# A change to a kernel

A Trainium2 kernel in raw Bass. Each change is traced through the code before it is run; then its result is given, and at the end why.

## The inputs

From the reference program:

~~~python
kernel_name = 'mk_conv_preact_d2_conv_nchw384_r4_25cd39'
_drawn_inputs = setup_inputs
def setup_inputs(seed: int=0):
    np.random.seed(seed)
    _w = jnp.asarray
    def _rec_inputs():
        import jax
        import jax.numpy as jnp
        _gk = jax.random.key(seed)
        x = -0.0002221 + 1 * jax.random.normal(jax.random.fold_in(_gk, 1), (16, 96, 16, 16), jnp.float32)
        return x
    x = _rec_inputs()
    def _L0_conv_setup():
        import jax, jax.numpy as jnp
        import numpy as np
        from jax import lax
        NUM_HEADS = 8
        EPS = 1e-12
        def _l2norm(t):
            n = jnp.sqrt(jnp.sum(t * t, axis=-1, keepdims=True))
            return t / jnp.maximum(n, EPS)
        key = jax.random.key(seed)
        k1, k2, k3, k4 = jax.random.split(key, 4)
        b, c, h, w = (16, 96, 16, 16)
        x = jax.random.normal(k1, (b, c, h, w), dtype=jnp.float32)
        w_qkv = jax.random.normal(k2, (3 * c, c), dtype=jnp.float32) * (1.0 / np.sqrt(c))
        w_dw = jax.random.normal(k3, (3 * c, 1, 3, 3), dtype=jnp.float32) * (1.0 / 3.0)
        w_proj = jax.random.normal(k4, (c, c), dtype=jnp.float32) * (1.0 / np.sqrt(c))
        temperature = jnp.ones((1, NUM_HEADS, 1, 1), dtype=jnp.float32)
        return {'x': x, 'w_qkv': w_qkv, 'w_dw': w_dw, 'w_proj': w_proj, 'temperature': temperature}
    _L0_conv_all = _L0_conv_setup()
    _L0_conv_in = {k: v for k, v in _L0_conv_all.items() if k in ('w_qkv', 'w_dw', 'w_proj', 'temperature')}
    del _L0_conv_all
    def _L1_conv_setup():
        import jax, jax.numpy as jnp
        import numpy as np
        B, C, H, W = (32, 96, 28, 28)
        E, HID, K = (4, 96, 2)
        key = jax.random.key(seed)
        ks = jax.random.split(key, 5)
        x = jax.random.normal(ks[0], (B, C, H, W), jnp.float32)
        gate_w = jax.random.normal(ks[1], (C, E), jnp.float32) * 0.02
        gate_b = jnp.zeros((E,), jnp.float32)
        w1 = jax.random.normal(ks[2], (E, HID, C), jnp.float32) * 0.02
        b1 = jnp.zeros((E, HID), jnp.float32)
        w2 = jax.random.normal(ks[3], (E, C, HID), jnp.float32) * 0.02
        b2 = jnp.zeros((E, C), jnp.float32)
        return {'x': x, 'gate_w': gate_w, 'gate_b': gate_b, 'w1': w1, 'b1': b1, 'w2': w2, 'b2': b2}
    _L1_conv_all = _L1_conv_setup()
    _L1_conv_in = {k: v for k, v in _L1_conv_all.items() if k in ('gate_w', 'gate_b', 'w1', 'b1', 'w2', 'b2')}
    del _L1_conv_all
    return {'x': x, 'L0_conv_w_qkv': _L0_conv_in['w_qkv'], 'L0_conv_w_dw': _L0_conv_in['w_dw'], 'L0_conv_w_proj': _L0_conv_in['w_proj'], 'L0_conv_temperature': _L0_conv_in['temperature'], 'L1_conv_gate_w': _L1_conv_in['gate_w'], 'L1_conv_gate_b': _L1_conv_in['gate_b'], 'L1_conv_w1': _L1_conv_in['w1'], 'L1_conv_b1': _L1_conv_in['b1'], 'L1_conv_w2': _L1_conv_in['w2'], 'L1_conv_b2': _L1_conv_in['b2']}
def setup_inputs(seed=0):
    import zlib
    import numpy as np
    out = dict(_drawn_inputs(seed))
    spreads = {'L0_conv_temperature': (1.0, 0.6),
     'L1_conv_gate_b': (0.0, 0.8),
     'L1_conv_b1': (0.0, 0.335),
     'L1_conv_b2': (0.0, 0.1)}
    factors = {'L1_conv_gate_w': 8.0}
    for name, (base, spread) in spreads.items():
        noise = np.random.default_rng([zlib.crc32(name.encode()), seed]).standard_normal(out[name].shape)
        drawn = base * np.exp(spread * noise) if base else spread * noise
        out[name] = jnp.asarray(drawn.astype(out[name].dtype))
    for name, factor in factors.items():
        out[name] = (out[name] * factor).astype(out[name].dtype)
    return out
~~~

## The kernel

This version passes the check below. Parts that the changes do not touch are left out, as marked.

~~~python
from contextlib import ExitStack
import concourse.bass as bass
from concourse import mybir
ALU = mybir.AluOpType
ACT = mybir.ActivationFunctionType
AX = mybir.AxisListType
F32 = mybir.dt.float32
F16 = mybir.dt.float16
BF16 = mybir.dt.bfloat16
B, C, H, W = 16, 96, 16, 16
HW = H * W
PAIRS = B // 2
T = 2 * HW
TILES = T // 128
TAPS = 9
HEADS = 8
D = C // HEADS
GROUP = C // 32
EXPERTS = 4
ED = EXPERTS * C
MT = ED // 128
QK = 2 * C
GN_EPS = 1e-5
L2_EPS = 1e-12
X_SCALE = 16.0
W_SCALE = 16.0
TINY = 1e-20
TOP_DIFF = 14
URANK = 6
U = 2 * URANK
VP = W + 1
VROWS = 2 * H + 1
PACKS = 6
CONSTS = [("ident", 128), ("avg", C), ("dev", C), ("head", C), ("slot", D), ("tri", 16),
          ("sel", 2), ("part", 3)]
CONST_AT = {}
# ... lines 37 to 40 left out
CONST_W = _at
def build(nc, x, w_qkv, w_dw, w_proj, temperature, gate_w, gate_b, w1, b1, w2, b2, consts, out):
    ctx = ExitStack()
    with ctx:
        def sb(name, shape, dt=F32):
            return ctx.enter_context(nc.sbuf_tensor(name, shape, dt))
        def sem(name):
            return ctx.enter_context(nc.semaphore(name))
        cst = sb("cst", [128, CONST_W])
        def const(name, parts):
            a, b = CONST_AT[name]
            return cst[0:parts, a:b]
# ... lines 53 to 86 left out
        w1_hi = sb("w1_hi", [C, MT, 128], F16)
        w1_lo = sb("w1_lo", [C, MT, 128], F16)
        w2T = sb("w2T", [128, MT, C])
        x_sb = sb("x_sb", [C, PAIRS, T])
        stats = sb("stats", [C, 4, 6])
        mv = sb("mv", [C, 4, 2])
        dev2 = sb("dev2", [C, 4])
# ... lines 94 to 97 left out
        xs = [sb(f"xs{p}", [C, T]) for p in range(2)]
        grid = [3, 2, H + 2, W]
        x_a = [sb(f"x_a{p}", [128, *grid], F16) for p in range(2)]
        x_b = [sb(f"x_b{p}", [128, *grid], F16) for p in range(2)]
        x_c = [sb(f"x_c{p}", [C, *grid[1:]], F16) for p in range(2)]
        x_lo = [sb(f"x_lo{p}", [C, *grid], F16) for p in range(2)]
# ... lines 104 to 123 left out
        mix_sb = sb("mix_sb", [C, 2, C])
# ... lines 125 to 129 left out
        NT = PAIRS * TILES
# ... lines 131 to 168 left out
        bank = [ctx.enter_context(nc.psum_tensor(f"bank{n}", [128, 512], F32)) for n in range(8)]
# ... lines 170 to 172 left out
        small_ps = bank[4]
# ... lines 174 to 176 left out
        MEAN, DEVI, VAR, MIX, LOGIT = 0, 4, 8, 16, 16 + QK
        SQ, RK = QK, QK + 4
# ... lines 179 to 181 left out
        in_x = [sem(f"in_x{i}") for i in range(2)]
        in_rest = sem("in_rest")
        ones_set = sem("ones_set")
        pads_set = sem("pads_set")
# ... lines 186 to 194 left out
        temp_ready = sem("temp_ready")
        late_T = sem("late_T")
        late_set = sem("late_set")
        stats_done = sem("stats_done")
        mv_ready = sem("mv_ready")
        mean_ready = sem("mean_ready")
        dev_ready = sem("dev_ready")
# ... lines 202 to 207 left out
        hi_mid = sem("hi_mid")
        hi_ready = sem("hi_ready")
        lo_mid = sem("lo_mid")
        lo_right = sem("lo_right")
        lo_left = sem("lo_left")
        packed = [sem(f"packed{p}") for p in range(2)]
        w_packed = sem("w_packed")
        w1_step = sem("w1_step")
# ... lines 216 to 219 left out
        tile_done = sem("tile_done")
# ... lines 221 to 232 left out
        mix_done = sem("mix_done")
        mix_ready = sem("mix_ready")
        out_done = sem("out_done")
        x1_done = sem("x1_done")
# ... lines 237 to 263 left out
        def wait(eng, s, value):
            if not isinstance(value, int) or value > 0:
                eng.wait_ge(s, value)
        def wait_apart(eng, s, value):
            wait(eng, s, value)
            if not isinstance(value, int):
                eng.sem_inc(passed, 1)
        def pair_packed(pair, parity):
            return 8 * PACKS * (pair - parity) + 16 * PACKS
        def inner(t, dx):
            return t[0:C, dx, :, 1:H + 1, :]
        def window(t, half, dy):
            r = 8 * half + dy
            return t[:, r:r + 8, :].rearrange("c h w -> c (h w)")
        def turns(eng, turn):
            def short(i):
                turn(i, i % 2, i + 1 < PAIRS, 0 <= i < PAIRS, 0 <= i - 1 < PAIRS, 0 <= i - 2 < PAIRS,
                     0 <= i - 3 < PAIRS - 1)
            for i in range(-1, 3):
                short(i)
            with eng.Fori(1, 3) as k:
                turn(2 * k + 1, 1, True, True, True, True, True)
                turn(2 * k + 2, 0, True, True, True, True, True)
            for i in range(7, PAIRS + 2):
                short(i)
        def v_window(dy, dx):
            at = (1 + dy) * VP + 1 + dx
            return v_grid[:, at:at + VROWS * VP].rearrange("c (r w) -> c r w", w=VP)[:, :, 0:W]
        block = ctx.enter_context(nc.Block())
        @block.sync
        def _(eng):
            def load(i, landed):
                eng.dma_start(x_sb[:, i, :].rearrange("c (b t) -> c b t", b=2), x_dram[i]).then_inc(landed, 16)
            def pack(i, par):
                wait_apart(eng, hi_ready, i + 1)
                wait_apart(eng, tile_done, 4 * (i - 1))
                eng.dma_start(x_b[par][0:C], x_a[par][0:C]).then_inc(packed[par], 16)
                wait_apart(eng, lo_left, i + 1)
                wait_apart(eng, lo_right, i + 1)
                eng.dma_start(x_a[par][C:128], x_lo[par][0:32]).then_inc(packed[par], 16)
                eng.dma_start(x_b[par][C:128], x_lo[par][32:64]).then_inc(packed[par], 16)
                for dx in range(3):
                    eng.dma_start(x_c[par][32 * dx:32 * dx + 32], x_lo[par][64:C, dx]).then_inc(packed[par], 16)
            load(0, in_x[0])
            eng.dma_start(wdw_all[:, :], w_dw[0:QK].rearrange("o a b c -> (o a b c)").unsqueeze(0)
                          .broadcast_to([C, QK * TAPS])).then_inc(in_dw, 16)
            load(1, in_x[1])
            pack(0, 0)
            eng.wait_ge(wc_hi_set, 3)
            eng.dma_start(w_a[C:128, :, :], w_a[0:32, :, :]).then_inc(w_packed, 16)
            eng.dma_start(w_b[C:128, :, :], w_a[32:64, :, :]).then_inc(w_packed, 16)
            for dx in range(3):
                eng.dma_start(w_c[32 * dx:32 * dx + 32, :, :],
                              w_a[64:C, :, :].rearrange("c (y x) o -> c y x o", y=3)[:, :, dx, :]).then_inc(w_packed, 16)
            for dst, src in ((wproj_sb[:, :], w_proj), (gate_w_sb[:, :], gate_w),
                             (w1_sb[:, :, :], w1.rearrange("e d c -> (e d) c")
                              .rearrange("(m p) c -> p m c", p=128)),
                             (w2_sb[:, :].rearrange("p (e d) -> p e d", e=EXPERTS), w2.rearrange("e o d -> o e d")),
                             (b2_sb[:, :], b2),
                             (gate_b_sb[:, :], gate_b.unsqueeze(0).broadcast_to([128, EXPERTS])),
                             (temp_all[:, :], temperature.rearrange("a h b c -> a (h b c)").broadcast_to([C, HEADS]))):
                eng.dma_start(dst, src).then_inc(in_late, 16)
            eng.dma_start(b1_sb[:, :], b1.rearrange("e d -> (e d)").rearrange("(m p) -> p m", p=128),
                          allow_slow_non_contiguous=True).then_inc(in_late, 16)
            for i in range(2, PAIRS):
                load(i, in_rest)
            pack(1, 1)
            with eng.Fori(1, PAIRS // 2) as k:
                for p in range(2):
                    pack(2 * k + p, p)
            with eng.Fori(0, PAIRS // 2) as k:
                for p in range(2):
                    i = 2 * k + p
                    eng.wait_ge(y_taken, i + 1)
                    eng.dma_start(out_dram[i], out_sb[p][:, :].rearrange("c (b t) -> c b t", b=2))\
                       .then_inc(stored[p], 16)
            for p in range(2):
                eng.wait_ge(stored[p], 16 * PAIRS // 2)
        @block.scalar
        def _(eng):
# ... lines 344 to 347 left out
            def copy_late():
                eng.wait_ge(late_T, 1)
                eng.copy(wprojT[:, :], out_ps[0:C, 0:C])
                eng.copy(w1_hi[:, :, :], hid_ps[1][0:C, 0:ED].rearrange("p (m d) -> p m d", m=MT))
                eng.copy(w2T[:, :, :], hid_ps[2][:, 0:MT * C].rearrange("p (m d) -> p m d", m=MT))\
                   .then_inc(late_set, 1)
            def take_v(i):
                eng.wait_ge(v_ready, i + 1)
                wait(eng, tap_done, 8 * i)
                if isinstance(i, int) and i == 0:
                    eng.wait_ge(pads_set, 1)
                grid = v_grid[:, VP:VP + 2 * (H + 1) * VP].rearrange(
                    "c (b h w) -> c b h w", b=2, w=VP)[:, :, 0:H, 1:W + 1]
                eng.copy(grid, v_ps[0:C, :].rearrange("c (b h w) -> c b h w", b=2, w=W)).then_inc(v_taken, 1)
            def centre_tap(i, par):
                eng.wait_ge(v_taken, i + 1)
                wait(eng, out_done, i - 1)
                if isinstance(i, int) and i == 0:
                    eng.wait_ge(prep, 6)
                eng.activation(v_acc[par][:, :, :], v_window(0, 0), ACT.Copy, scale=v_taps[:, 4:5])\
                   .then_inc(v_init, 1)
            def take_qk(i, b):
                eng.wait_ge(tile_done, TILES * i + 2 * b + 2)
                wait(eng, gram_done, i)
                src = qk_ps[b][:, 0:2 * QK].rearrange("p (t o) -> p t o", t=2)
                eng.copy(qk_sb[:, 2 * b:2 * b + 2, :], src)
                eng.activation(qk_sq[:, 2 * b:2 * b + 2, :], src, ACT.Square).then_inc(qk_taken, 1)
            def relu(m, par):
                for n in range(MT):
                    eng.wait_ge(hid_done, MT * m + n + 1)
                    eng.activation(hidden[:, m, n, :], hid_ps[n][:, :], ACT.Relu,
                                   bias=b1_sb[:, n:n + 1], scale=w1_back[:, n:n + 1]).then_inc(hid_free, 1)
            def turn(i, par, nxt, conv, att, moe, hid):
                q = 1 - par
                if conv:
                    take_v(i)
                eng.wait_ge(mean_ready, i + 2)
                eng.activation(dev2[:, :], small_ps[0:C, DEVI:DEVI + 4], ACT.Square).then_inc(dev_ready, 1)
                if conv:
                    centre_tap(i, par)
                if nxt:
                    eng.wait_ge(norm_done, i + 2)
                    wait(eng, lo_mid, i)
                    for b in range(2):
                        a = eng.activation(xs[q][:, b * HW:(b + 1) * HW], x_sb[:, i + 1, b * HW:(b + 1) * HW],
                                           ACT.Identity, scale=rstd[:, b:b + 1], bias=shift[:, b:b + 1])
                    a.then_inc(xs_ready, 1)
                    eng.wait_ge(xs_ready, i + 2)
                    wait(eng, tile_done, 4 * i)
                    if isinstance(i, int) and i <= 0:
                        eng.wait_ge(pads_set, i + 2)
                    src = xs[q][:, :].rearrange("c (b h w) -> c b h w", b=2, w=W)
                    eng.copy(inner(x_a[q], 1), src).then_inc(hi_mid, 1)
                    eng.copy(inner(x_a[q], 0)[:, :, :, 1:W], src[:, :, :, 0:W - 1])
                    eng.copy(inner(x_a[q], 2)[:, :, :, 0:W - 1], src[:, :, :, 1:W]).then_inc(hi_ready, 1)
                    eng.wait_ge(lo_mid, i + 2)
                    eng.copy(inner(x_lo[q], 2)[:, :, :, 0:W - 1], inner(x_lo[q], 1)[:, :, :, 1:W]).then_inc(lo_left, 1)
                if att:
                    eng.wait_ge(sc_ready, i)
                    eng.activation(sc_exp[:, :, :], sc_in[:, :, :], ACT.Exp).then_inc(exp_ready, 1)
                if conv:
                    take_qk(i, 0)
                if moe:
                    eng.wait_ge(norm_done, i + 2)
                    wait(eng, hid_free, MT * (i - 4) + MT + 3)
                    for b in range(2):
                        a = eng.activation(xn2[par][:, b * HW:(b + 1) * HW], x_sb[:, i - 2, b * HW:(b + 1) * HW],
                                           ACT.Identity, scale=rstd[:, 2 + b:3 + b], bias=shift[:, 2 + b:3 + b])
                    a.then_inc(xn2_ready, 1)
                    eng.wait_ge(xn2_ready, i - 1)
                    eng.copy(xn2_hi[par][:, :], xn2[par][:, :]).then_inc(xn2_hi_ready, 1)
                if att:
                    eng.wait_ge(mix_done, i)
                    wait(eng, out_done, i - 1)
                    eng.copy(mix_sb[:, :, :], small_ps[0:C, MIX:MIX + QK].rearrange("p (b o) -> p b o", b=2))\
                       .then_inc(mix_ready, 1)
                if isinstance(i, int) and i == -1:
                    for g in range(3):
                        eng.wait_ge(wc_full, g + 1)
                        eng.copy(w_a[0:C, 3 * g:3 * g + 3, :], wc[:, 3 * g:3 * g + 3, :]).then_inc(wc_hi_set, 1)
                        if g == 0:
                            eng.copy(wv_hi[:, :], v_ps[0:C, 0:C]).then_inc(wv_set, 1)
                if conv:
                    take_qk(i, 1)
                if isinstance(i, int) and i == 0:
                    copy_late()
                if hid:
                    relu(i - 3, q)
            turns(eng, turn)
            eng.wait_ge(g_step, 2)
            eng.activation(g_exp[:, :, :], g_in[:, :, :], ACT.Exp).then_inc(g_exp_ready, 1)
            relu(PAIRS - 1, 1)
            eng.wait_ge(g_step, TOP_DIFF)
            eng.activation(top_exp[:, :], top_diff[:, :], ACT.Exp).then_inc(top_exp_ready, 1)
            for n in range(4):
# ... lines 443 to 446 left out
        def _(eng):
            eng.memset(mv[:, :, :], 1.0)
            eng.memset(minus_half[:, :], -0.5).then_inc(ones_set, 1)
            for p in range(2):
                for t in (x_a[p], x_lo[p]):
                    for row in (0, H + 1):
                        eng.memset(t[0:C, :, :, row, :], 0.0)
                    eng.memset(inner(t, 0)[:, :, :, 0:1], 0.0)
                    z = eng.memset(inner(t, 2)[:, :, :, W - 1:W], 0.0)
                if p == 0:
                    z = eng.memset(v_grid[:, :], 0.0)
                z.then_inc(pads_set, 1)
            eng.memset(ones[:, :], 1.0).then_inc(ones_set, 1)
            def turn(i, par, nxt, conv, att, moe, hid):
                q = 1 - par
                if att:
                    sq = qk_sq[:, :, :].rearrange("p (b h) o -> p b h o", b=2)
                    wait_apart(eng, qk_taken, 2 * i)
                    eng.tensor_tensor(sq_sum[:, :, :], sq[:, :, 0, :], sq[:, :, 1, :], ALU.add).then_inc(sq_ready, 1)
                eng.wait_ge(eps_ready, i + 2)
                eng.tensor_tensor(rstd[:, :], var_eps[:, :], minus_half[:, :], ALU.pow).then_inc(rstd_ready, 1)
                if att:
                    eng.wait_ge(norm2_ready, i)
                    eng.tensor_tensor(rnorm[:, :], norm2[:, :], minus_half[:, :], ALU.pow).then_inc(rnorm_ready, 1)
                if nxt:
                    wait_apart(eng, lo_mid, i + 2)
                    eng.tensor_copy(inner(x_lo[q], 0)[:, :, :, 1:W], inner(x_lo[q], 1)[:, :, :, 0:W - 1])\
                       .then_inc(lo_right, 1)
                if moe:
                    wait_apart(eng, xn2_hi_ready, i - 1)
                    eng.tensor_tensor(xn2_lo[par][:, :], xn2[par][:, :], xn2_hi[par][:, :], ALU.subtract)\
                       .then_inc(xn2_lo_ready, 1)
            turns(eng, turn)
        @block.tensor
        def _(eng):
            def prepare_qkv():
                eng.wait_ge(prep, 5)
                for s in range(3):
                    to = sc_ps[0:C, s * C:(s + 1) * C] if s < 2 else v_ps[0:C, 0:C]
                    mm = eng.transpose(to, wqkv_scaled[:, s, :], const("ident", C)[:, 0:C])
                mm.then_inc(wT_ready, 1)
            def prepare_late():
                eng.wait_ge(w1_step, 4)
                eng.transpose(out_ps[0:C, 0:C], wproj_sb[:, :], const("ident", C)[:, 0:C])
                for m in range(MT):
                    eng.transpose(hid_ps[1][0:C, m * 128:(m + 1) * 128], w1_scaled[:, m, :], const("ident", 128))
                    mm = eng.transpose(hid_ps[2][:, m * C:(m + 1) * C], w2_sb[:, m * 128:(m + 1) * 128],
                                       const("ident", C)[:, 0:C])
                mm.then_inc(late_T, 1)
            def conv_taps(i, par, n, first, last):
                b, half = n // 2, n % 2
                if half == 0 and first == 0:
                    wait(eng, qk_taken, 2 * i + b - 1)
                ps = qk_ps[b][:, half * QK:(half + 1) * QK]
                for t in range(first, last):
# ... lines 502 to 516 left out
            def norm_means(i):
                eng.wait_ge(mv_ready, i + 2)
                wait(eng, norm_done, i + 1)
                wait(eng, logit_free, i - 1)
                if isinstance(i, int) and i == -1:
                    eng.wait_ge(in_c, 16)
                eng.matmul(small_ps[0:C, MEAN:MEAN + 4], const("avg", C), mv[:, :, 0], start=True, stop=True)
                eng.matmul(small_ps[0:C, DEVI:DEVI + 4], const("dev", C), mv[:, :, 0], start=True, stop=True)\
                   .then_inc(mean_ready, 1)
            def norm_vars(i):
                eng.wait_ge(vd_ready, i + 2)
                eng.matmul(small_ps[0:C, VAR:VAR + 4], const("avg", C), var_dev[:, :], start=True, stop=True)\
                   .then_inc(var_ready, 1)
            def project_v(i, par):
                eng.wait_ge(hi_ready, i + 1)
                eng.wait_ge(lo_mid, i + 1)
                wait(eng, v_taken, i)
                wait(eng, hid_free, MT * (i - 4) + 4)
                if isinstance(i, int) and i == 0:
                    eng.wait_ge(wv_set, 2)
                for n, (wt, xt) in enumerate(((wv_hi, x_a), (wv_lo, x_a), (wv_hi, x_lo))):
                    mm = eng.matmul(v_ps[0:C, :], wt[:, :], inner(xt[par], 1), start=(n == 0), stop=(n == 2))
                mm.then_inc(v_ready, 1)
            def gram(i):
                eng.wait_ge(qk_taken, 2 * i)
                wait(eng, rk_taken, i - 1)
                for b in range(2):
                    for h in range(2):
                        eng.matmul(sc_ps[0:C, b * C:(b + 1) * C], qk_sb[:, 2 * b + h, 0:C],
                                   qk_sb[:, 2 * b + h, C:QK], start=(h == 0), stop=(h == 1))
            def norms(i):
                eng.wait_ge(sq_ready, i)
                if isinstance(i, int) and i == 1:
                    eng.wait_ge(ones_set, 2)
                for b in range(2):
                    for kind in range(2):
                        at = SQ + 2 * kind + b
                        mm = eng.matmul(sc_ps[0:C, at:at + 1], sq_sum[:, b, kind * C:(kind + 1) * C],
                                        ones[:, 0:1], start=True, stop=True)
                mm.then_inc(gram_done, 1)
            def spread_rk(i):
                eng.wait_ge(diag_ready, i)
                eng.matmul(sc_ps[0:C, RK:RK + 2 * D], const("head", C), k_diag[:, :, :].rearrange("p b e -> p (b e)"),
                           start=True, stop=True).then_inc(rk_done, 1)
            def mix_heads(i):
                eng.wait_ge(attn_ready, i)
                eng.wait_ge(norm_done, i + 2)
                if isinstance(i, int) and i == 1:
                    eng.wait_ge(late_set, 1)
                for b in range(2):
                    mm = eng.matmul(small_ps[0:C, MIX + b * C:MIX + (b + 1) * C], attn[:, b, :], wprojT[:, :],
                                    start=True, stop=True)
                mm.then_inc(mix_done, 1)
            def apply_mix(i, par):
                eng.wait_ge(mix_ready, i)
                eng.wait_ge(tap_done, 8 * i)
                wait(eng, x1_done, i - 1)
                for b in range(2):
                    mm = eng.matmul(out_ps[0:C, b * HW:(b + 1) * HW], mix_sb[:, b, :],
                                    v_acc[1 - par][:, b * (H + 1):b * (H + 1) + H, :].rearrange("c h w -> c (h w)"),
                                    start=True, stop=True)
                mm.then_inc(out_done, 1)
            def gate(i, par, att):
                eng.wait_ge(xn2_ready, i - 1)
                if att:
                    eng.wait_ge(mix_ready, i)
                else:
                    eng.wait_ge(norm_done, i + 2)
                for t in range(TILES):
                    mm = eng.matmul(small_ps[:, LOGIT + 4 * t:LOGIT + 4 * t + 4], xn2[par][:, t * 128:(t + 1) * 128],
                                    gate_w_sb[:, :], start=True, stop=True)
                mm.then_inc(gate_done, 1)
            def first(m, par, lo, hi, v_count):
                for n in range(lo, hi):
                    eng.wait_ge(hid_free, MT * m + n + 1)
                    if n == 0:
                        if isinstance(m, int) and m == 0:
                            eng.wait_ge(w1_step, 5)
                        wait(eng, v_taken, v_count)
                        eng.wait_ge(xn2_lo_ready, m + 1)
                    ps = hid_ps[n][:, :]
                    eng.matmul(ps, w1_hi[:, n, :], xn2_hi[par][:, :], start=True, stop=False)
                    eng.matmul(ps, w1_lo[:, n, :], xn2_hi[par][:, :], start=False, stop=False)
                    eng.matmul(ps, w1_hi[:, n, :], xn2_lo[par][:, :], start=False, stop=True).then_inc(hid_done, 1)
            def turn(i, par, nxt, conv, att, moe, hid):
                if conv:
                    project_v(i, par)
                if att:
                    gram(i)
                norm_means(i)
                if conv:
                    conv_taps(i, par, 0, 0, 3)
                if att:
                    norms(i)
                norm_vars(i)
                if conv:
                    conv_taps(i, par, 0, 3, TAPS)
                    conv_taps(i, par, 1, 0, TAPS)
                    conv_taps(i, par, 2, 0, 3)
                if att:
                    spread_rk(i)
                if conv:
                    conv_taps(i, par, 2, 3, TAPS)
                    conv_taps(i, par, 3, 0, TAPS)
                if isinstance(i, int) and i == -1:
                    prepare_qkv()
                if isinstance(i, int) and i == 0:
                    prepare_late()
                if att:
                    mix_heads(i)
                if hid:
                    first(i - 3, 1 - par, 0, 2, i + 1 if conv else PAIRS)
                if att:
                    apply_mix(i, par)
                if moe:
                    gate(i, par, att)
                if hid:
                    first(i - 3, 1 - par, 2, MT, 0)
            turns(eng, turn)
            first(PAIRS - 1, 1, 0, MT, PAIRS)
            eng.wait_ge(present_ready, 1)
# ... lines 638 to 644 left out
            eng.wait_ge(on_cols_ready, 1)
            eng.wait_ge(x1_done, PAIRS)
            eng.matmul(out_ps[0:U, 0:C], on_cols[:, :], b2_sb[:, :], start=True, stop=True).then_inc(bias_done, 1)
            eng.wait_ge(u_ready, 1)
            eng.wait_ge(rk_taken, PAIRS)
# ... lines 650 to 656 left out
            def coefs(i):
                for m in range(MT):
                    wait_apart(eng, mixed_done, MT * i + m - MT + 1)
                    eng.matmul(bank[m][:, :], spread[:, m * 128:(m + 1) * 128], u_sb[:, bass.ts(i, T)],
                               start=True, stop=True).then_inc(coef_done, 1)
            def second(i, par):
                wait_apart(eng, y_taken, i - 1)
                ps = y_ps[par][0:C, :]
                eng.matmul(ps, bias_u[:, :], u_sb[:, bass.ts(i, T)], start=True, stop=False)
                for m in range(MT):
                    eng.wait_ge(mixed_done, MT * i + m + 1)
                    mm = eng.matmul(ps, w2T[:, m, :], h_mixed[par][:, m, :], start=False, stop=(m == MT - 1))
                mm.then_inc(y_done, 1)
# ... lines 670 to 687 left out
        def _(eng):
            eng.sem_inc(logit_free, 1)
            def prep_scales():
                eng.wait_ge(in_w, 32)
                eng.tensor_reduce(max_w[:, :], wqkv_sb[:, :, :], AX.X, ALU.max, apply_absolute_value=True)
                eng.tensor_reduce(max_dw[:, :], wdw_sb[:, :, :], AX.X, ALU.max, apply_absolute_value=True)\
                   .then_inc(prep, 1)
                eng.wait_ge(prep, 1)
                eng.tensor_tensor(row_max[:, 0:2], max_w[:, 0:2], max_dw[:, 0:2], ALU.mult)
                eng.tensor_copy(row_max[:, 2:3], max_w[:, 2:3]).then_inc(prep, 1)
                eng.wait_ge(prep, 2)
                eng.tensor_scalar(row_max[:, :], row_max[:, :], TINY, 1.0 / W_SCALE, ALU.max, ALU.mult)\
                   .then_inc(prep, 1)
                eng.wait_ge(prep, 3)
                eng.reciprocal(row_scale[:, :], row_max[:, :]).then_inc(prep, 1)
                eng.wait_ge(prep, 4)
                eng.tensor_tensor(wqkv_scaled[:, :, :], wqkv_sb[:, :, :],
                                  row_scale[:, :].unsqueeze(2).broadcast_to([C, 3, C]), ALU.mult).then_inc(prep, 1)
                eng.tensor_scalar(v_taps[:, :], wdw_sb[:, 2, :], row_max[:, 2:3], 1.0 / X_SCALE,
                                  ALU.mult, ALU.mult).then_inc(prep, 1)
# ... lines 708 to 723 left out
            def prep_w1():
                eng.wait_ge(in_late, 16 * 8)
                eng.tensor_reduce(max_w1[:, :], w1_sb[:, :, :], AX.X, ALU.max, apply_absolute_value=True)\
                   .then_inc(w1_step, 1)
                eng.wait_ge(w1_step, 1)
                eng.tensor_scalar(w1_row_max[:, :], max_w1[:, :], TINY, 1.0 / W_SCALE, ALU.max, ALU.mult)\
                   .then_inc(w1_step, 1)
                eng.wait_ge(w1_step, 2)
                eng.tensor_scalar(w1_back[:, :], w1_row_max[:, :], 1.0 / X_SCALE, None, ALU.mult)
                eng.reciprocal(w1_scale[:, :], w1_row_max[:, :]).then_inc(w1_step, 1)
                eng.wait_ge(w1_step, 3)
                eng.tensor_tensor(w1_scaled[:, :, :], w1_sb[:, :, :],
                                  w1_scale[:, :].unsqueeze(2).broadcast_to([128, MT, C]), ALU.mult)\
                   .then_inc(w1_step, 1)
# ... lines 738 to 747 left out
                eng.tensor_reduce(temp_sb[:, :], temp_own[:, :], AX.X, ALU.add).then_inc(temp_ready, 1)
                eng.wait_ge(temp_ready, 2)
                eng.wait_ge(floors_set, 2)
            def channel_stats(i, nxt, moe):
                if nxt:
                    for b in range(2):
                        s = eng.bn_stats(stats[:, b, :], x_sb[:, i + 1, b * HW:(b + 1) * HW])
                if moe:
                    wait_apart(eng, x1_done, i - 1)
                    for b in range(2):
                        s = eng.bn_stats(stats[:, 2 + b, :], x_sb[:, i - 2, b * HW:(b + 1) * HW])
                if nxt or moe:
                    s.then_inc(stats_done, 1)
                else:
                    eng.sem_inc(stats_done, 1)
                wait_apart(eng, stats_done, i + 2)
                if isinstance(i, int) and i == -1:
                    eng.wait_ge(ones_set, 1)
                for b in ((0, 1) if nxt else ()) + ((2, 3) if moe else ()):
                    s = eng.bn_aggr(mv[:, b, :], stats[:, b, :])
                if nxt or moe:
                    s.then_inc(mv_ready, 1)
                else:
                    eng.sem_inc(mv_ready, 1)
            def low_parts(i, q):
                eng.wait_ge(hi_mid, i + 2)
                wait(eng, tile_done, 4 * i)
                if isinstance(i, int) and i <= 0:
                    eng.wait_ge(pads_set, i + 2)
                src = inner(x_lo[q], 1)
                eng.tensor_tensor(src, xs[q][:, :].rearrange("c (b h w) -> c b h w", b=2, w=W),
                                  inner(x_a[q], 1), ALU.subtract).then_inc(lo_mid, 1)
            def turn(i, par, nxt, conv, att, moe, hid):
                q = 1 - par
                a, m = i - 1, i - 2
                if isinstance(i, int) and i <= 0:
                    eng.wait_ge(in_x[i + 1], 16)
                if isinstance(i, int) and i == 1:
                    eng.wait_ge(in_rest, 16 * (PAIRS - 2))
                channel_stats(i, nxt, moe)
                eng.wait_ge(mv_ready, i + 2)
                eng.wait_ge(dev_ready, i + 2)
                eng.tensor_tensor(var_dev[:, :], mv[:, :, 1], dev2[:, :], ALU.add).then_inc(vd_ready, 1)
                if isinstance(i, int) and i == -1:
                    prep_scales()
                if isinstance(i, int) and i == 1:
                    prep_late()
                    eng.wait_ge(late_set, 1)
                    eng.tensor_tensor(w1_lo[:, :, :], hid_ps[1][0:C, 0:ED].rearrange("p (m d) -> p m d", m=MT),
                                      w1_hi[:, :, :], ALU.subtract).then_inc(w1_step, 1)
                if att:
                    eng.wait_ge(gram_done, i)
# ... lines 800 to 821 left out
                       .then_inc(diag_ready, 1)
                    eng.tensor_scalar(q_fac[:, :], rnorm[:, 0:2], temp_sb[:, 0:1], None, ALU.mult)\
                       .then_inc(sm_step, 1)
                if nxt:
                    low_parts(i, q)
                if att:
                    eng.wait_ge(rk_done, i)
                    eng.wait_ge(sm_step, SM * a + 3)
# ... lines 830 to 837 left out
                    eng.wait_ge(sm_step, SM * a + 5)
                    eng.tensor_tensor(sc_in[:, :, :], sc_qk[:, :, :], sc_max[:, :].unsqueeze(2).broadcast_to([C, 2, D]),
                                      ALU.subtract).then_inc(sc_ready, 1)
                if conv:
                    taps(i, par, 2, 3)
                if att:
                    eng.wait_ge(exp_ready, i)
                    eng.tensor_reduce(sc_sum[:, :], sc_exp[:, :, :], AX.X, ALU.add).then_inc(sm_step, 1)
# ... lines 846 to 850 left out
                    eng.wait_ge(sm_step, SM * a + 8)
                    wait(eng, mix_done, i - 1)
                    for b in range(2):
                        s = eng.tensor_tensor(attn[:, b, :].rearrange("p (h e) -> p h e", h=HEADS),
# ... lines 855 to 861 left out
                if isinstance(i, int) and i == 0:
                    prep_w1()
                if conv:
                    taps(i, par, 5, 8)
                if att:
                    eng.wait_ge(out_done, i)
                    eng.tensor_tensor(x_sb[:, a, :], x_sb[:, a, :], out_ps[0:C, :], ALU.add).then_inc(x1_done, 1)
                if moe:
                    eng.wait_ge(gate_done, i - 1)
                    eng.scalar_tensor_tensor(
                        out=logits[:, m, :, :],
                        in0=small_ps[:, LOGIT:LOGIT + 4 * TILES].rearrange("p (t e) -> p t e", t=TILES),
                        scalar=1.0 / X_SCALE, in1=gate_b_sb[:, :].unsqueeze(1).broadcast_to([128, TILES, EXPERTS]),
                        op0=ALU.mult, op1=ALU.add).then_inc(logit_free, 1)
            SM = 8
            OUTER = [(dy, dx) for dy in (-1, 0, 1) for dx in (-1, 0, 1) if (dy, dx) != (0, 0)]
            def taps(i, par, lo, hi):
                if lo == 0:
                    eng.wait_ge(v_init, i + 1)
                for n in range(lo, hi):
                    dy, dx = OUTER[n]
                    t = 3 * (dy + 1) + dx + 1
                    wait(eng, tap_done, 8 * i + n)
                    eng.scalar_tensor_tensor(out=v_acc[par][:, :, :], in0=v_window(dy, dx), scalar=v_taps[:, t:t + 1],
                                             in1=v_acc[par][:, :, :], op0=ALU.mult, op1=ALU.add).then_inc(tap_done, 1)
            turns(eng, turn)
            steps = [0]
            def step(ins):
                steps[0] += 1
                ins.then_inc(g_step, 1)
                eng.wait_ge(g_step, steps[0])
# ... lines 893 to 960 left out
            def mix(i, par):
                wait(eng, y_done, i - 1)
                for m in range(MT):
                    eng.wait_ge(coef_done, MT * i + m + 1)
                    eng.tensor_tensor(h_mixed[par][:, m, :], hidden[:, i, m, :], bank[m][:, :], ALU.mult)\
                       .then_inc(mixed_done, 1)
            def add(i, par):
                eng.wait_ge(y_done, i + 1)
                wait(eng, stored[par], 8 * (i - par))
                eng.tensor_tensor(out_sb[par][:, :], x_sb[:, i, :], y_ps[par][0:C, :], ALU.add)\
                   .then_inc(y_taken, 1)
# ... lines 972 to 1001 left out
_INS = ["x", "L0_conv_w_qkv", "L0_conv_w_dw", "L0_conv_w_proj", "L0_conv_temperature", "L1_conv_gate_w",
        "L1_conv_gate_b", "L1_conv_w1", "L1_conv_b1", "L1_conv_w2", "L1_conv_b2"]
def kernel(**inputs):
# ... lines 1005 to 1010 left out
    for name, a in named:
        arrays[f"in_{name}"] = a
        args.append(nc.dram_tensor(f"in_{name}", a.shape, mybir.dt.from_np(a.dtype), kind="ExternalInput").ap())
    out = nc.dram_tensor("out_0", (B, C, H, W), F32, kind="ExternalOutput").ap()
# ... lines 1015 to 1018 left out
~~~

## The check

Each version is built for the chip and then run in the instruction-level simulator with its race detector on. The run must end, and the outputs must be finite and agree with the reference within bounds. A version can fail by a data race, a semaphore race, a deadlock, NaN or inf, wrong values, a read of memory that it has not written, or a refusal by the build. The simulator fills memory that was never written with NaN and refuses most reads of bytes that still belong to an earlier tile.

## Change 1, to the kernel above

~~~diff
--- before.py
+++ after.py
@@ -87,7 +87,7 @@
         w1_hi = sb("w1_hi", [C, MT, 128], F16)
         w1_lo = sb("w1_lo", [C, MT, 128], F16)
         w2T = sb("w2T", [128, MT, C])
-        x_sb = sb("x_sb", [C, PAIRS, T])
+        x_sb = sb("x_sb", [C, PAIRS + 1, T])
         stats = sb("stats", [C, 4, 6])
         mv = sb("mv", [C, 4, 2])
         dev2 = sb("dev2", [C, 4])
@@ -195,7 +195,8 @@
         temp_ready = sem("temp_ready")
         late_T = sem("late_T")
         late_set = sem("late_set")
-        stats_done = sem("stats_done")
+        x_stats_done = sem("x_stats_done")
+        x1_stats_done = sem("x1_stats_done")
         mv_ready = sem("mv_ready")
         mean_ready = sem("mean_ready")
         dev_ready = sem("dev_ready")
@@ -208,8 +209,7 @@
         hi_mid = sem("hi_mid")
         hi_ready = sem("hi_ready")
         lo_mid = sem("lo_mid")
-        lo_right = sem("lo_right")
-        lo_left = sem("lo_left")
+        lo_ready = sem("lo_ready")
         packed = [sem(f"packed{p}") for p in range(2)]
         w_packed = sem("w_packed")
         w1_step = sem("w1_step")
@@ -298,8 +298,7 @@
                 wait_apart(eng, hi_ready, i + 1)
                 wait_apart(eng, tile_done, 4 * (i - 1))
                 eng.dma_start(x_b[par][0:C], x_a[par][0:C]).then_inc(packed[par], 16)
-                wait_apart(eng, lo_left, i + 1)
-                wait_apart(eng, lo_right, i + 1)
+                wait_apart(eng, lo_ready, i + 1)
                 eng.dma_start(x_a[par][C:128], x_lo[par][0:32]).then_inc(packed[par], 16)
                 eng.dma_start(x_b[par][C:128], x_lo[par][32:64]).then_inc(packed[par], 16)
                 for dx in range(3):
@@ -372,8 +371,8 @@
                 src = qk_ps[b][:, 0:2 * QK].rearrange("p (t o) -> p t o", t=2)
                 eng.copy(qk_sb[:, 2 * b:2 * b + 2, :], src)
                 eng.activation(qk_sq[:, 2 * b:2 * b + 2, :], src, ACT.Square).then_inc(qk_taken, 1)
-            def relu(m, par):
-                for n in range(MT):
+            def relu(m, lo, hi):
+                for n in range(lo, hi):
                     eng.wait_ge(hid_done, MT * m + n + 1)
                     eng.activation(hidden[:, m, n, :], hid_ps[n][:, :], ACT.Relu,
                                    bias=b1_sb[:, n:n + 1], scale=w1_back[:, n:n + 1]).then_inc(hid_free, 1)
@@ -400,11 +399,14 @@
                     eng.copy(inner(x_a[q], 1), src).then_inc(hi_mid, 1)
                     eng.copy(inner(x_a[q], 0)[:, :, :, 1:W], src[:, :, :, 0:W - 1])
                     eng.copy(inner(x_a[q], 2)[:, :, :, 0:W - 1], src[:, :, :, 1:W]).then_inc(hi_ready, 1)
-                    eng.wait_ge(lo_mid, i + 2)
-                    eng.copy(inner(x_lo[q], 2)[:, :, :, 0:W - 1], inner(x_lo[q], 1)[:, :, :, 1:W]).then_inc(lo_left, 1)
                 if att:
                     eng.wait_ge(sc_ready, i)
                     eng.activation(sc_exp[:, :, :], sc_in[:, :, :], ACT.Exp).then_inc(exp_ready, 1)
+                if nxt:
+                    eng.wait_ge(lo_mid, i + 2)
+                    src = inner(x_lo[q], 1)
+                    eng.copy(inner(x_lo[q], 0)[:, :, :, 1:W], src[:, :, :, 0:W - 1])
+                    eng.copy(inner(x_lo[q], 2)[:, :, :, 0:W - 1], src[:, :, :, 1:W]).then_inc(lo_ready, 1)
                 if conv:
                     take_qk(i, 0)
                 if moe:
@@ -416,11 +418,6 @@
                     a.then_inc(xn2_ready, 1)
                     eng.wait_ge(xn2_ready, i - 1)
                     eng.copy(xn2_hi[par][:, :], xn2[par][:, :]).then_inc(xn2_hi_ready, 1)
-                if att:
-                    eng.wait_ge(mix_done, i)
-                    wait(eng, out_done, i - 1)
-                    eng.copy(mix_sb[:, :, :], small_ps[0:C, MIX:MIX + QK].rearrange("p (b o) -> p b o", b=2))\
-                       .then_inc(mix_ready, 1)
                 if isinstance(i, int) and i == -1:
                     for g in range(3):
                         eng.wait_ge(wc_full, g + 1)
@@ -432,11 +429,18 @@
                 if isinstance(i, int) and i == 0:
                     copy_late()
                 if hid:
-                    relu(i - 3, q)
+                    relu(i - 3, 0, 1)
+                if att:
+                    eng.wait_ge(mix_done, i)
+                    wait(eng, out_done, i - 1)
+                    eng.copy(mix_sb[:, :, :], small_ps[0:C, MIX:MIX + QK].rearrange("p (b o) -> p b o", b=2))\
+                       .then_inc(mix_ready, 1)
+                if hid:
+                    relu(i - 3, 1, MT)
             turns(eng, turn)
             eng.wait_ge(g_step, 2)
             eng.activation(g_exp[:, :, :], g_in[:, :, :], ACT.Exp).then_inc(g_exp_ready, 1)
-            relu(PAIRS - 1, 1)
+            relu(PAIRS - 1, 0, MT)
             eng.wait_ge(g_step, TOP_DIFF)
             eng.activation(top_exp[:, :], top_diff[:, :], ACT.Exp).then_inc(top_exp_ready, 1)
             for n in range(4):
@@ -447,6 +451,7 @@
         def _(eng):
             eng.memset(mv[:, :, :], 1.0)
             eng.memset(minus_half[:, :], -0.5).then_inc(ones_set, 1)
+            eng.memset(x_sb[:, PAIRS, :], 0.0).then_inc(ones_set, 1)
             for p in range(2):
                 for t in (x_a[p], x_lo[p]):
                     for row in (0, H + 1):
@@ -457,6 +462,11 @@
                     z = eng.memset(v_grid[:, :], 0.0)
                 z.then_inc(pads_set, 1)
             eng.memset(ones[:, :], 1.0).then_inc(ones_set, 1)
+            def low_parts(i, q):
+                wait_apart(eng, hi_mid, i + 2)
+                wait_apart(eng, tile_done, 4 * i)
+                eng.tensor_tensor(inner(x_lo[q], 1), xs[q][:, :].rearrange("c (b h w) -> c b h w", b=2, w=W),
+                                  inner(x_a[q], 1), ALU.subtract).then_inc(lo_mid, 1)
             def turn(i, par, nxt, conv, att, moe, hid):
                 q = 1 - par
                 if att:
@@ -469,9 +479,7 @@
                     eng.wait_ge(norm2_ready, i)
                     eng.tensor_tensor(rnorm[:, :], norm2[:, :], minus_half[:, :], ALU.pow).then_inc(rnorm_ready, 1)
                 if nxt:
-                    wait_apart(eng, lo_mid, i + 2)
-                    eng.tensor_copy(inner(x_lo[q], 0)[:, :, :, 1:W], inner(x_lo[q], 1)[:, :, :, 0:W - 1])\
-                       .then_inc(lo_right, 1)
+                    low_parts(i, q)
                 if moe:
                     wait_apart(eng, xn2_hi_ready, i - 1)
                     eng.tensor_tensor(xn2_lo[par][:, :], xn2[par][:, :], xn2_hi[par][:, :], ALU.subtract)\
@@ -547,7 +555,7 @@
             def norms(i):
                 eng.wait_ge(sq_ready, i)
                 if isinstance(i, int) and i == 1:
-                    eng.wait_ge(ones_set, 2)
+                    eng.wait_ge(ones_set, 3)
                 for b in range(2):
                     for kind in range(2):
                         at = SQ + 2 * kind + b
@@ -622,16 +630,16 @@
                     prepare_qkv()
                 if isinstance(i, int) and i == 0:
                     prepare_late()
+                if hid:
+                    first(i - 3, 1 - par, 0, 2, i + 1 if conv else PAIRS)
                 if att:
                     mix_heads(i)
                 if hid:
-                    first(i - 3, 1 - par, 0, 2, i + 1 if conv else PAIRS)
+                    first(i - 3, 1 - par, 2, MT, 0)
                 if att:
                     apply_mix(i, par)
                 if moe:
                     gate(i, par, att)
-                if hid:
-                    first(i - 3, 1 - par, 2, MT, 0)
             turns(eng, turn)
             first(PAIRS - 1, 1, 0, MT, PAIRS)
             eng.wait_ge(present_ready, 1)
@@ -748,46 +756,33 @@
                 eng.tensor_reduce(temp_sb[:, :], temp_own[:, :], AX.X, ALU.add).then_inc(temp_ready, 1)
                 eng.wait_ge(temp_ready, 2)
                 eng.wait_ge(floors_set, 2)
-            def channel_stats(i, nxt, moe):
+            def x_stats(j):
+                for b in range(2):
+                    s = eng.bn_stats(stats[:, b, :], x_sb[:, j, b * HW:(b + 1) * HW])
+                s.then_inc(x_stats_done, 1)
+            def x1_stats(j):
+                wait_apart(eng, x1_done, j + 1)
+                for b in range(2):
+                    s = eng.bn_stats(stats[:, 2 + b, :], x_sb[:, j, b * HW:(b + 1) * HW])
+                s.then_inc(x1_stats_done, 1)
+            def channel_means(i, nxt, moe):
                 if nxt:
-                    for b in range(2):
-                        s = eng.bn_stats(stats[:, b, :], x_sb[:, i + 1, b * HW:(b + 1) * HW])
+                    wait_apart(eng, x_stats_done, i + 2)
                 if moe:
-                    wait_apart(eng, x1_done, i - 1)
-                    for b in range(2):
-                        s = eng.bn_stats(stats[:, 2 + b, :], x_sb[:, i - 2, b * HW:(b + 1) * HW])
-                if nxt or moe:
-                    s.then_inc(stats_done, 1)
-                else:
-                    eng.sem_inc(stats_done, 1)
-                wait_apart(eng, stats_done, i + 2)
-                if isinstance(i, int) and i == -1:
-                    eng.wait_ge(ones_set, 1)
+                    wait_apart(eng, x1_stats_done, i - 1)
                 for b in ((0, 1) if nxt else ()) + ((2, 3) if moe else ()):
                     s = eng.bn_aggr(mv[:, b, :], stats[:, b, :])
-                if nxt or moe:
-                    s.then_inc(mv_ready, 1)
-                else:
-                    eng.sem_inc(mv_ready, 1)
-            def low_parts(i, q):
-                eng.wait_ge(hi_mid, i + 2)
-                wait(eng, tile_done, 4 * i)
-                if isinstance(i, int) and i <= 0:
-                    eng.wait_ge(pads_set, i + 2)
-                src = inner(x_lo[q], 1)
-                eng.tensor_tensor(src, xs[q][:, :].rearrange("c (b h w) -> c b h w", b=2, w=W),
-                                  inner(x_a[q], 1), ALU.subtract).then_inc(lo_mid, 1)
+                s.then_inc(mv_ready, 1)
             def turn(i, par, nxt, conv, att, moe, hid):
                 q = 1 - par
                 a, m = i - 1, i - 2
-                if isinstance(i, int) and i <= 0:
-                    eng.wait_ge(in_x[i + 1], 16)
-                if isinstance(i, int) and i == 1:
-                    eng.wait_ge(in_rest, 16 * (PAIRS - 2))
-                channel_stats(i, nxt, moe)
+                if att:
+                    taps(a, q, 6, 7)
                 eng.wait_ge(mv_ready, i + 2)
                 eng.wait_ge(dev_ready, i + 2)
                 eng.tensor_tensor(var_dev[:, :], mv[:, :, 1], dev2[:, :], ALU.add).then_inc(vd_ready, 1)
+                if att:
+                    taps(a, q, 7, 8)
                 if isinstance(i, int) and i == -1:
                     prep_scales()
                 if isinstance(i, int) and i == 1:
@@ -822,8 +817,8 @@
                        .then_inc(diag_ready, 1)
                     eng.tensor_scalar(q_fac[:, :], rnorm[:, 0:2], temp_sb[:, 0:1], None, ALU.mult)\
                        .then_inc(sm_step, 1)
-                if nxt:
-                    low_parts(i, q)
+                if conv:
+                    taps(i, par, 2, 3)
                 if att:
                     eng.wait_ge(rk_done, i)
                     eng.wait_ge(sm_step, SM * a + 3)
@@ -838,8 +833,13 @@
                     eng.wait_ge(sm_step, SM * a + 5)
                     eng.tensor_tensor(sc_in[:, :, :], sc_qk[:, :, :], sc_max[:, :].unsqueeze(2).broadcast_to([C, 2, D]),
                                       ALU.subtract).then_inc(sc_ready, 1)
-                if conv:
-                    taps(i, par, 2, 3)
+                if isinstance(i, int) and i == -1:
+                    eng.wait_ge(in_x[1], 16)
+                if isinstance(i, int) and i == 0:
+                    eng.wait_ge(in_rest, 16 * (PAIRS - 2))
+                ahead = not isinstance(i, int) or i + 2 < PAIRS
+                if ahead:
+                    x_stats(i + 2)
                 if att:
                     eng.wait_ge(exp_ready, i)
                     eng.tensor_reduce(sc_sum[:, :], sc_exp[:, :, :], AX.X, ALU.add).then_inc(sm_step, 1)
@@ -862,10 +862,11 @@
                 if isinstance(i, int) and i == 0:
                     prep_w1()
                 if conv:
-                    taps(i, par, 5, 8)
+                    taps(i, par, 5, 6)
                 if att:
                     eng.wait_ge(out_done, i)
                     eng.tensor_tensor(x_sb[:, a, :], x_sb[:, a, :], out_ps[0:C, :], ALU.add).then_inc(x1_done, 1)
+                    x1_stats(a)
                 if moe:
                     eng.wait_ge(gate_done, i - 1)
                     eng.scalar_tensor_tensor(
@@ -873,6 +874,8 @@
                         in0=small_ps[:, LOGIT:LOGIT + 4 * TILES].rearrange("p (t e) -> p t e", t=TILES),
                         scalar=1.0 / X_SCALE, in1=gate_b_sb[:, :].unsqueeze(1).broadcast_to([128, TILES, EXPERTS]),
                         op0=ALU.mult, op1=ALU.add).then_inc(logit_free, 1)
+                if ahead or att:
+                    channel_means(i + 1, ahead, att)
             SM = 8
             OUTER = [(dy, dx) for dy in (-1, 0, 1) for dx in (-1, 0, 1) if (dy, dx) != (0, 0)]
             def taps(i, par, lo, hi):
@@ -884,6 +887,10 @@
                     wait(eng, tap_done, 8 * i + n)
                     eng.scalar_tensor_tensor(out=v_acc[par][:, :, :], in0=v_window(dy, dx), scalar=v_taps[:, t:t + 1],
                                              in1=v_acc[par][:, :, :], op0=ALU.mult, op1=ALU.add).then_inc(tap_done, 1)
+            eng.wait_ge(in_x[0], 16)
+            x_stats(0)
+            eng.wait_ge(ones_set, 1)
+            channel_means(-1, True, False)
             turns(eng, turn)
             steps = [0]
             def step(ins):
~~~

### Trace

1. The diff, hunk by hunk.
- `x_sb` grows from 8 to 9 pair slots.
- `stats_done` becomes `x_stats_done` and `x1_stats_done`; `lo_right` and `lo_left` become `lo_ready`.
- Sync `pack` waits on `lo_ready`.
- Scalar: `relu` takes a range. The `x_lo` shifted copies (dx 0 and 2) both run here, after the Exp. The `mix_sb` copy moves between relu 0 and relu 1..3.
- Memset engine: a memset of `x_sb[:, PAIRS, :]` on `ones_set`; `low_parts` arrives here, and the dx 0 copy leaves.
- Tensor: `norms` waits for `ones_set` 3; `first` 0..2 moves before `mix_heads`, and 2..3 before `apply_mix` and `gate`.
- Vector: statistics move one turn ahead (`x_stats`, `x1_stats`, `channel_means`); `low_parts` leaves; taps 6 and 7 of pair i-1 move into the head of turn i; a prologue is added.

2. The extra slot. In the Fori, `ahead` is always true and i reaches 6, so `x_stats(8)` reads `x_sb[:, 8, :]`. Is it written first? The memset gives `ones_set` 2 and `ones` gives 3. Tensor waits for 3 in `norms(1)`, and vector waits for `gram_done` at turn 1, well before turn 6. Written and ordered. The slot adds 512 x 4 = 2048 bytes per partition; the total cannot be formed from the printed lines.

3. Counts of the statistics. `x_stats(j)` brings `x_stats_done` to j+1. `channel_means(-1)` waits for 1, and `channel_means(i+1)` waits for i+3, which `x_stats(i+2)` gives. For i=6 that is 9. `x1_stats(i-1)` makes `x1_stats_done` i, and the wait is (i+1)-1 = i. `mv_ready` is 1 after the prologue and i+3 at the end of turn i, so turn i's wait for i+2 holds. Turns 7 and 8 run only the `att` half, giving 10 and 11, and turn 9 waits for 11. Consistent.

4. Overwriting `mv`. `channel_means(i+1)` writes at the end of turn i. Tensor's reads in `norm_means(i)` precede `mean_ready`, hence `dev_ready` i+2, which vector waited for earlier in the turn. For Tensor's reads, closed by `eng.wait_ge(dev_ready, i + 2)`.

5. Removed input waits. `in_x[0]` moved to the prologue, `in_x[1]` to turn -1 and `in_rest` 96 to turn 0, each before the matching `x_stats`. Scalar reads `x_sb[i+1]` behind `norm_done`, which vector reaches later. Could turn 0's wait on `in_rest` stall? Sync needs `lo_ready` 1 and `wc_hi_set` 3 first, both scalar increments of turn -1, so nothing in turn 0 is needed.

6. `low_parts` on its new engine. Operands are SBUF only, and the shape is that of `inner`. It waits for `hi_mid` i+2 and `tile_done` 4i. The dropped `pads_set` wait covered borders; the dx 1 interior written here is disjoint from those memsets. Scalar's dx 0 and 2 writes follow its own `pads_set` wait and `lo_mid` i+2. `xs[q]` reuse is held by `wait(eng, lo_mid, i)`.

7. Moved taps. Does anything that vector waits for in between depend on taps 6 and 7? Tap n's wait is `wait(eng, tap_done, 8 * i + n)`, and each tap adds one. At the end of turn 0 the last call is `taps(i, par, 5, 6)`, and that call's own wait is for 5, so `tap_done` is 6.

8. Vector at turn 1 (`att` true, a=0): `taps(a, q, 6, 7)` waits for 6 and makes `tap_done` 7. Then `eng.wait_ge(mv_ready, i + 2)` wants 3, already given in turn 0. Then `eng.wait_ge(dev_ready, i + 2)` wants 3. Only after it and the `var_dev` instruction comes `taps(a, q, 7, 8)`, which would make `tap_done` 8.

9. Scalar at turn 1 (`conv` true): `take_v(i)` is the first call. It contains `wait(eng, tap_done, 8 * i)`, which wants 8. The line after it in the turn is `eng.wait_ge(mean_ready, i + 2)` followed by the Square with `.then_inc(dev_ready, 1)`. Turns -1 and 0 gave `dev_ready` 2; the third increment lies behind `take_v(1)`.

10. Could another source break this? `dev_ready` is raised only by that Square; scalar's whole `turn` body is printed, and the diff leaves `take_v` at its head. `tap_done` is raised in `taps`. Part of vector's turn is left out, including the calls for taps 0, 1, 3 and 4. But every tap in order waits for its own number, and `taps(0, ..., 7, 8)` is the eighth of pair 0 and printed behind the `dev_ready` wait. So vector holds at `dev_ready` 3 with `tap_done` 7, and scalar holds at `tap_done` 8 with `dev_ready` 2. Before the change `taps(i, par, 5, 8)` finished in turn i, so `tap_done` was 8 before vector began turn 1.

11. Does turn 0 have the same shape? `8 * 0` is no wait, and `att` is false, so vector has no moved tap there. Scalar passes `take_v(0)` on `v_ready` 1, and `dev_ready` reaches 2. The first meeting is turn 1.

12. Remaining places, briefly. `mix_heads` now follows `first` 0..2, whose `hid_free` and `hid_done` needs are met by earlier relus; scalar does relu 0 before waiting for `mix_done`. `first` 2..3 needs relus of the previous m only. No second cycle appears there, and those turns (3 onward) are never reached. `lo_ready` rides on the second of two copies on ScalarE; the Trainium skill calls that engine's queue strict FIFO.

13. Weighing: no race, unwritten read or illegal operand turned up before turn 1. The cycle between `dev_ready` 3 and `tap_done` 8 does not depend on timing and is met on every schedule. Forecast: scalar and vector stop for ever at turn 1.

Verdict before the run: it deadlocks (chance of passing: 3 in 100).

### Result

The version deadlocked.

~~~text
DeadlockException: Deadlock detected!
simulate(): machine quiescent with 52 timeline(s) still parked — deadlock:
  core 0 I-101: parked on SemWait { wait: SyncWait { sync_type: semaphore, id: 132, ant_name: Some("hi_ready"), wait_mode: sem_ge_reg, wait_value: None, wait_reg: Some("SP_tmp_98") }, receive_overhead_ns: 0 }
  core 0 I-1963: parked on SemWait { wait: SyncWait { sync_type: semaphore, id: 124, ant_name: Some("dev_ready"), wait_mode: sem_ge_imm, wait_value: Some(3), wait_reg: None }, receive_overhead_ns: 7 }
  core 0 I-218: parked on SemWait { wait: SyncWait { sync_type: semaphore, id: 142, ant_name: Some("tap_done"), wait_mode: sem_ge_imm, wait_value: Some(8), wait_reg: None }, receive_overhead_ns: 8 }
[cut]
~~~

## Trying a fix

Steps 8 and 9 found it: I-1963 is vector's wait for `dev_ready` 3, and I-218 is scalar's for `tap_done` 8. The repair must raise the eighth tap before that wait; widening the first moved call does so and still carries both taps into the next turn.

~~~diff
--- before.py
+++ after.py
@@ -778,10 +778,8 @@
                 a, m = i - 1, i - 2
                 if att:
-                    taps(a, q, 6, 7)
+                    taps(a, q, 6, 8)
                 eng.wait_ge(mv_ready, i + 2)
                 eng.wait_ge(dev_ready, i + 2)
                 eng.tensor_tensor(var_dev[:, :], mv[:, :, 1], dev2[:, :], ALU.add).then_inc(vd_ready, 1)
-                if att:
-                    taps(a, q, 7, 8)
                 if isinstance(i, int) and i == -1:
                     prep_scales()
~~~

At turn 1 both taps need only earlier taps, so `tap_done` reaches 8 and scalar passes `take_v(1)` to raise `dev_ready` to 3. The total stays eight taps a pair, turn 8 included. What remains is whatever the early stop hid: the new order of relu and `first`, the statistics a turn ahead, and lines left out around `hid_free`. Those chains look closed in the printed code, so a pass is likely. Chance of passing: 85 in 100.

The patched version passed the check.

The pass confirms that raising the eighth tap ahead of the `dev_ready` wait opens the cycle; the patched version was not run on a chip. The patch cures the fault. It gives up the placing of tap 7 behind `var_dev`, so that instruction now follows both taps. The patch's text says that the repair must raise the eighth tap before that wait; that is too strong. Scalar could be mended instead, by putting the Square ahead of `take_v(i)`: `norm_means(i)` needs nothing from that call.

## Why change 1 failed

The rule comes from the code and the message: an engine's stream reaches no later increment while it is parked on an earlier wait. Before the change, vector finished a pair's taps in that pair's own turn, so scalar's wait on `tap_done` in the next turn's `take_v` needed nothing from behind that turn's `dev_ready` wait. A chip would hang as well, because the debugging page of the Trainium skill names an unsatisfiable set of semaphore waits as a usual cause of hangs (not run).

The trace in hindsight. The forecast was right, and steps 7 to 10 decided it. One detail of step 12 is wrong, on which the verdict does not rest: `first` has no wait on `hid_done`; it raises that semaphore, and `relu` waits for it. Step 10 relied on calls for taps 0, 1, 3 and 4 in left-out lines, but the parked wait for 8 and the printed eighth tap bear it out. The patched version's pass agrees, for the build and the simulator, with what steps 2 to 6 and 12 held sound, and it settles the size that step 2 could not total: the ninth `x_sb` slot, the statistics counts, the moved input waits, `low_parts` and the tensor reordering pass together, though no run tested any of them alone. The trace named no second fault, and the pass shows none.

To carry over. When work that raises a semaphore is moved behind a wait, check whether the increment that this wait needs lies, directly or through other engines, behind a wait for a count that the moved work must supply.
